# Dividing the `h + tanh(h)` sum of the FFN loop between VectorE and GpSimd by row group

A Trainium2 kernel in raw Bass, reviewed for correctness before it was run.

## The reference

~~~python
import numpy as np
import jax
import jax.numpy as jnp
def _softmax(x, axis=-1):
    return jax.nn.softmax(x, axis=axis)
def _gelu(x):
    return jax.nn.gelu(x, approximate=True)
def _silu(x):
    return jax.nn.silu(x)
def _sigmoid(x):
    return jax.nn.sigmoid(x)
def _layernorm(x, axis=-1, eps=1e-05):
    m = jnp.mean(x, axis=axis, keepdims=True)
    v = jnp.var(x, axis=axis, keepdims=True)
    return (x - m) / jnp.sqrt(v + eps)
def _scatter_add(tgt, idx, src, axis=0):
    return tgt.at[idx].add(src)
def _segment_sum(src, seg, n):
    return jax.ops.segment_sum(src, seg, n)
kernel_name = 'mk_gnn_ffn_d1_gnn_r32_e7085c'
def setup_inputs(seed: int=0):
    np.random.seed(seed)
    _w = jnp.asarray
    def _rec_inputs():
        import jax
        import jax.numpy as jnp
        _gk = jax.random.key(seed)
        x = -0.0002117 + 1 * jax.random.normal(jax.random.fold_in(_gk, 1), (3125, 256), jnp.float32)
        src = jax.random.randint(jax.random.fold_in(_gk, 2), (50000,), 0, 3125, jnp.int32)
        dst = jnp.minimum((3125 * jax.random.uniform(jax.random.fold_in(_gk, 3), (50000,)) ** 2.0).astype(jnp.int32), 99999)
        _o = jnp.argsort(dst, stable=True)
        src = src[_o]
        dst = dst[_o]
        edge_weight = jax.random.uniform(jax.random.fold_in(_gk, 12), (50000,), jnp.float32, 0.0, 0.999999)
        return (x, src, dst, edge_weight)
    x, src, dst, edge_weight = _rec_inputs()
    def _L0_gnn_setup():
        import jax, jax.numpy as jnp
        import numpy as np
        N = 3125
        E = 50000
        IN_FEATS = 256
        OUT_FEATS = 256
        EPS_WSUM = 1e-08
        EPS_NORM = 1e-12
        key = jax.random.key(seed)
        k1, k2, k3, k4, k5 = jax.random.split(key, 5)
        x = jax.random.normal(k1, (N, IN_FEATS), dtype=jnp.float32)
        edge_index = jax.random.randint(k2, (2, E), 0, N, dtype=jnp.int64)
        edge_weight = jax.random.uniform(k3, (E,), dtype=jnp.float32)
        lim = float(np.sqrt(6.0 / (IN_FEATS + OUT_FEATS)) * np.sqrt(2.0))
        W_self = jax.random.uniform(k4, (OUT_FEATS, IN_FEATS), dtype=jnp.float32, minval=-lim, maxval=lim)
        W_neigh = jax.random.uniform(k5, (OUT_FEATS, IN_FEATS), dtype=jnp.float32, minval=-lim, maxval=lim)
        bias = jnp.zeros((OUT_FEATS,), dtype=jnp.float32)
        return {'x': x, 'edge_index': edge_index, 'edge_weight': edge_weight, 'W_self': W_self, 'W_neigh': W_neigh, 'bias': bias}
    _L0_gnn_all = _L0_gnn_setup()
    _L0_gnn_in = {k: v for k, v in _L0_gnn_all.items() if k in ('W_self', 'W_neigh', 'bias')}
    del _L0_gnn_all
    def _L0_ffn_setup():
        import jax, jax.numpy as jnp
        import numpy as np
        C = 256
        EPS = 1e-05
        N_ITERS = 30
        def _layernorm(x, w, bias):
            mu = jnp.mean(x, axis=-1, keepdims=True)
            var = jnp.mean(jnp.square(x - mu), axis=-1, keepdims=True)
            return (x - mu) * jax.lax.rsqrt(var + EPS) * w + bias
        key = jax.random.key(seed)
        kx, kw, kb, klw, klb = jax.random.split(key, 5)
        x = jax.random.normal(kx, (8, 64, C), dtype=jnp.float32)
        bound = 1.0 / np.sqrt(C)
        W = jax.random.uniform(kw, (C, C), minval=-bound, maxval=bound, dtype=jnp.float32)
        b = jax.random.uniform(kb, (C,), minval=-bound, maxval=bound, dtype=jnp.float32)
        ln_w = jnp.ones((C,), dtype=jnp.float32)
        ln_b = jnp.zeros((C,), dtype=jnp.float32)
        return {'x': x, 'ln_w': ln_w, 'ln_b': ln_b, 'W': W, 'b': b}
    _L0_ffn_all = _L0_ffn_setup()
    _L0_ffn_in = {k: v for k, v in _L0_ffn_all.items() if k in ('ln_w', 'ln_b', 'W', 'b')}
    del _L0_ffn_all
    return {'x': x, 'src': src, 'dst': dst, 'edge_weight': edge_weight, 'L0_gnn_W_self': _L0_gnn_in['W_self'], 'L0_gnn_W_neigh': _L0_gnn_in['W_neigh'], 'L0_gnn_bias': _L0_gnn_in['bias'], 'L0_ffn_ln_w': _L0_ffn_in['ln_w'], 'L0_ffn_ln_b': _L0_ffn_in['ln_b'], 'L0_ffn_W': _L0_ffn_in['W'], 'L0_ffn_b': _L0_ffn_in['b']}
def reference(x, src, dst, edge_weight, L0_gnn_W_self, L0_gnn_W_neigh, L0_gnn_bias, L0_ffn_ln_w, L0_ffn_ln_b, L0_ffn_W, L0_ffn_b):
    import jax
    import jax.numpy as jnp
    def _L0_gnn_ref(x, edge_index, edge_weight, W_self, W_neigh, bias):
        import jax, jax.numpy as jnp
        import numpy as np
        N = 3125
        E = 50000
        IN_FEATS = 256
        OUT_FEATS = 256
        EPS_WSUM = 1e-08
        EPS_NORM = 1e-12
        row, col = (edge_index[0], edge_index[1])
        weighted = x[row] * edge_weight[:, None]
        num = jax.ops.segment_sum(weighted, col, num_segments=N)
        wsum = jax.ops.segment_sum(edge_weight, col, num_segments=N)
        wsum = jnp.maximum(wsum, EPS_WSUM)
        neigh = num / wsum[:, None]
        out = x @ W_self.T + neigh @ W_neigh.T + bias
        nrm = jnp.maximum(jnp.linalg.norm(out, axis=-1, keepdims=True), EPS_NORM)
        return out / nrm
    def _L0_ffn_ref(x, ln_w, ln_b, W, b):
        import jax, jax.numpy as jnp
        import numpy as np
        C = 256
        EPS = 1e-05
        N_ITERS = 30
        def _layernorm(x, w, bias):
            mu = jnp.mean(x, axis=-1, keepdims=True)
            var = jnp.mean(jnp.square(x - mu), axis=-1, keepdims=True)
            return (x - mu) * jax.lax.rsqrt(var + EPS) * w + bias
        def step(h, _):
            h = h + 0.01 * jnp.tanh(h)
            h = h * jax.nn.sigmoid(h)
            h = _layernorm(h, ln_w, ln_b)
            h = jnp.einsum('bsc,dc->bsd', h, W) + b
            return (h, None)
        x, _ = jax.lax.scan(step, x, None, length=N_ITERS)
        return x
    edge_index = jnp.stack([src, dst])
    x = x + _L0_gnn_ref(_layernorm(x, axis=-1), edge_index, edge_weight, L0_gnn_W_self, L0_gnn_W_neigh, L0_gnn_bias)
    x = x + _L0_ffn_ref(_layernorm(x, axis=-1)[None], L0_ffn_ln_w, L0_ffn_ln_b, L0_ffn_W, L0_ffn_b)[0]
    return x
_drawn_inputs = setup_inputs
def setup_inputs(seed=0):
    import zlib
    import numpy as np
    out = dict(_drawn_inputs(seed))
    spreads = {'L0_gnn_bias': (0.0, 0.732), 'L0_ffn_ln_w': (1.0, 0.2), 'L0_ffn_ln_b': (0.0, 0.1)}
    factors = {}
    for name, (base, spread) in spreads.items():
        noise = np.random.default_rng([zlib.crc32(name.encode()), seed]).standard_normal(out[name].shape)
        drawn = base * np.exp(spread * noise) if base else spread * noise
        out[name] = jnp.asarray(drawn.astype(out[name].dtype))
    for name, factor in factors.items():
        out[name] = (out[name] * factor).astype(out[name].dtype)
    return out
~~~

## The kernel before

This version passed the check below.

~~~python
from contextlib import ExitStack
import concourse.bass as bass
from concourse import mybir
F32 = mybir.dt.float32
F16 = mybir.dt.float16
I32 = mybir.dt.int32
ALU = mybir.AluOpType
ACT = mybir.ActivationFunctionType
AX_X = mybir.AxisListType.X
def gnn_ffn_kernel(nc, x, src, dst, edge_weight, w_self, w_neigh, gnn_bias, ln_w, ln_b, w_ffn, b_ffn, out):
    N, C = x.shape
    E = src.shape[0]
    STEPS = 30
    LN_EPS = 1e-5
    EPS_WSUM = 1e-8
    EPS_NORM = 1e-12
    Y_SCALE = 100.0
    P = 125
    NT = N // P
    PT = 128
    KC = C // 128
    GT = 5
    NG = NT // GT
    W = 64
    W_SHIFT = 6
    EG = 256
    RQ = 98
    GROUPS = 2 * RQ
    LAST = E - (GROUPS - 1) * EG
    SPAN = N + W
    RING = 28
    RG = RING // 2
    SEG = 4
    SEGS = RING // SEG
    BODIES = GROUPS // RG
    assert N == NT * P and NT == NG * GT and C == 256 and 0 < LAST <= EG and E >= EG
    assert NT * KC * P <= RING * C and GROUPS % RG == 0 and RING % SEG == 0 and 1 << W_SHIFT == W
    ln1_dram = nc.dram_tensor("ln1_scratch", [N, C], F32, kind="Internal").ap()
    with ExitStack() as ctx:
        def sb(name, shape, dt=F32):
            return ctx.enter_context(nc.sbuf_tensor(name, shape, dt))
        def sem(name):
            return ctx.enter_context(nc.semaphore(name))
        x_sb = sb("x_sb", [P, NT, C])
        y_sb = sb("y_sb", [P, NT, C])
        work = sb("work", [P, NT, C])
        gath = sb("gath", [128, RING, C])
        hT = gath[:, :, :].rearrange("p r c -> p (r c)").bitcast(F16)[:, 0:NT * KC * 2 * PT].rearrange(
            "p (t k s n) -> p t k s n", t=NT, k=KC, s=2)[:, :, :, :, 0:P]
        lnT = sb("lnT", [128, 2, KC, P])
        numT = sb("numT", [128, KC + 1, SPAN])
        h16 = numT[0:P, :, :].rearrange("p a c -> p (a c)").bitcast(F16)[:, 0:NT * 2 * C].rearrange(
            "p (s t c) -> p s t c", t=NT, s=2)
        iota_f = sb("iota_f", [128, SPAN])
        small_i = sb("small_i", [128, 2, EG], I32)
        rows_w = sb("rows_w", [128, 2, EG])
        rows_d = sb("rows_d", [128, 2, EG])
        rows_s = sb("rows_s", [128, 2, EG])
        src_i = sb("src_i", [128, 2, EG], I32)
        tab_cols = sb("tab_cols", [128, 4])
        tab_max = sb("tab_max", [128, 2])
        tab_int = sb("tab_int", [128, 2], I32)
        tab = sb("tab", [1, GROUPS, 2], I32)
        dstT = sb("dstT", [128, GROUPS + 1, 2])
        wT = sb("wT", [128, GROUPS + 1, 2])
        srcT = sb("srcT", [128, GROUPS * 2 + RING], I32)
        idx = sb("idx", [128, RING], I32)
        onehot = sb("onehot", [128, 2, 2, W])
        ident = sb("ident", [128, 128])
        ident16 = sb("ident16", [128, 128], F16)
        ones = sb("ones", [128, 128])
        w_raw = sb("w_raw", [128, 3, KC, C])
        w_fold = sb("w_fold", [128, KC, C])
        wT_all = sb("wT_all", [128, 4, KC, C])
        w16 = sb("w16", [128, 2, KC, C], F16)
        rowmean = sb("rowmean", [128, KC])
        lnw_bc = sb("lnw_bc", [128, C])
        bias_bc = sb("bias_bc", [P, C])
        bff_bc = sb("bff_bc", [P, C])
        lnb_col = sb("lnb_col", [128, KC])
        lnb_mat = sb("lnb_mat", [128, KC, P])
        st = sb("st", [P, NT, 6])
        mv = sb("mv", [P, NT, 2])
        rstd = sb("rstd", [P, NT])
        ssq = sb("ssq", [P, NT])
        sd = sb("sd", [P, NT])
        mhalf = sb("mhalf", [P, GT])
        var_step = sb("var_step", [P, NG, 4, GT])
        ZB = 5
        psA = ctx.enter_context(nc.psum_tensor("psA", [128, 3, 512], F32))
        psB = ctx.enter_context(nc.psum_tensor("psB", [128, ZB, 512], F32))
        s_dst = sem("dst_loaded")
        s_src = sem("src_loaded")
        s_wts = sem("edge_weights_loaded")
        s_x = [sem(f"x_loaded_{g}") for g in range(NG)]
        s_par = sem("parameters_loaded")
        s_ident = sem("ident_made")
        s_cst = sem("constants_made")
        s_dve = sem("vector_chain")
        s_act = sem("scalar_chain")
        s_tabT = sem("table_transposed")
        s_tabE = sem("table_evicted")
        s_stat0 = sem("x_stats_ready")
        s_ln1 = sem("ln1_made")
        s_ln1w = sem("ln1_in_dram")
        s_wTt = sem("weights_transposed")
        s_wTe = sem("weights_evicted")
        s_fold = sem("weights_folded")
        s_bff = sem("ffn_bias_product")
        s_xT = sem("ln1_transposed")
        s_xTe = sem("ln1T_evicted")
        s_self = sem("self_product")
        s_selfe = sem("self_evicted")
        s_idx = sem("indices_ready")
        s_g = [sem(f"gathered_{r}") for r in range(RING)]
        s_oh = sem("onehot_ready")
        s_go = sem("gathers_go")
        s_win = sem("window_product")
        s_num = sem("window_added")
        s_pad = sem("padding_made")
        s_xoh = sem("extra_onehot_ready")
        s_xwin = sem("extra_window_product")
        s_xnum = sem("extra_window_added")
        s_neigh = sem("neigh_ready")
        s_np = sem("neigh_product")
        s_gsum = sem("gnn_row_summed")
        s_ss = sem("row_squares_summed")
        s_var = sem("x_variance_ready")
        s_sd = sem("deviation_ready")
        s_rec = sem("x_rstd_ready")
        s_y = sem("rows_ready")
        s_tanh = sem("tanh_ready")
        s_u = sem("u_ready")
        s_silu = sem("silu_ready")
        s_w16 = sem("split_weights_ready")
        s_hi = sem("high_part_ready")
        s_lo = sem("low_part_ready")
        s_bn = sem("stats_ready")
        s_rstd = sem("rstd_ready")
        s_dev = sem("variance_chain")
        s_vare = sem("variance_ready")
        s_pool = sem("pool_chain")
        s_hT = sem("h_transposed")
        s_hTe = sem("hT_evicted")
        s_z = sem("ffn_product")
        s_res = sem("result_ready")
        s_out = sem("out_written")
        block = ctx.enter_context(nc.Block())
        x_dram = x.rearrange("(t p) c -> p t c", p=P)
        ln1_out = ln1_dram.rearrange("(t p) c -> p t c", p=P)
        out_dram = out.rearrange("(t p) c -> p t c", p=P)
        psT = psA[:, :, :].rearrange("p b c -> p (b c)").bitcast(F16).rearrange("p (m n) -> p m n", n=PT)
        PAIRS = [(0, 2), (2, 4), (4, 5)]
        NP = len(PAIRS)
        HI_ON_ACT = ()
        U_ON_POOL = ()
        K_END = STEPS * NG
        LAG = 4
        def rows_of(g):
            return slice(g * GT, (g + 1) * GT)
        def z_bank(g, n):
            return (g * NP + n) % ZB
        def before(k, g, d, start, end):
            if end and g - d >= 0:
                return None
            if start and g - d < 0:
                return None
            return k - d, (g - d) % NG
        def ffn_slots(eng, slot):
            for g in range(NG):
                slot(g, g, True, False)
            with eng.Fori(1, STEPS) as it:
                for g in range(NG):
                    slot(it * NG + g, g, False, False)
            for g in range(LAG):
                slot(K_END + g, g, False, True)
        def load_edges(eng, table, tile, s):
            full = table[0:RQ * EG].rearrange("(r k) -> r k", k=EG)
            eng.dma_start(tile[0:RQ, 0, :], full).then_inc(s, 16)
            rest = table[RQ * EG:(GROUPS - 1) * EG].rearrange("(r k) -> r k", k=EG)
            eng.dma_start(tile[0:RQ - 1, 1, :], rest).then_inc(s, 16)
            tail = table[(GROUPS - 1) * EG:E].rearrange("(a k) -> a k", a=1)
            eng.dma_start(tile[RQ - 1:RQ, 1, 0:LAST], tail).then_inc(s, 16)
        def fill_edges(eng, table, tile, s):
            fill = table[E - (EG - LAST):E].rearrange("(a k) -> a k", a=1)
            eng.dma_start(tile[RQ - 1:RQ, 1, LAST:EG], fill).then_inc(s, 16)
        @block.sync
        def _(sp):
            load_edges(sp, dst, small_i, s_dst)
            fill_edges(sp, dst, small_i, s_dst)
            for g in range(NG):
                sp.dma_start(x_sb[:, g * GT:(g + 1) * GT, :], x_dram[:, g * GT:(g + 1) * GT, :]).then_inc(s_x[g], 16)
            for m, w in enumerate((w_self, w_neigh, w_ffn)):
                sp.dma_start(w_raw[:, m, :, :], w.rearrange("(k p) c -> p k c", p=128)).then_inc(s_par, 16)
            sp.dma_start(lnw_bc[:], ln_w.rearrange("(a c) -> a c", a=1).broadcast_to([128, C])).then_inc(s_par, 16)
            sp.dma_start(bias_bc[:], gnn_bias.rearrange("(a c) -> a c", a=1).broadcast_to([P, C])).then_inc(s_par, 16)
            sp.dma_start(bff_bc[:], b_ffn.rearrange("(a c) -> a c", a=1).broadcast_to([P, C])).then_inc(s_par, 16)
            sp.dma_start(lnb_col[:], ln_b.rearrange("(k p) -> p k", p=128), allow_slow_non_contiguous=True).then_inc(s_par, 16)
            for g in range(NG):
                sp.wait_ge(s_ln1, (g + 1) * GT)
                sp.dma_start(ln1_out[:, g * GT:(g + 1) * GT, :], work[:, g * GT:(g + 1) * GT, :]).then_inc(s_ln1w, 16)
            for g in range(NG):
                sp.wait_ge(s_res, g + 1)
                sp.dma_start(out_dram[:, g * GT:(g + 1) * GT, :], y_sb[:, g * GT:(g + 1) * GT, :]).then_inc(s_out, 16)
            sp.wait_ge(s_out, 16 * NG)
            sp.wait_ge(s_ln1w, 16 * NG)
        @block.gpsimd
        def _(pool):
            nc.gpsimd.memset(ident[:], 0.0).then_inc(s_pool, 1)
            pool.wait_ge(s_pool, 1)
            nc.gpsimd.affine_select(out=ident[:], in_=ident[:], compare_op=ALU.not_equal, fill=1.0, base=0,
                                    pattern=[[-1, 128]], channel_multiplier=1).then_inc(s_ident, 1)
            nc.gpsimd.memset(ones[:], 1.0).then_inc(s_cst, 1)
            nc.gpsimd.iota(iota_f[:], pattern=[[1, SPAN]], base=0, channel_multiplier=0,
                           allow_small_or_imprecise_dtypes=True).then_inc(s_cst, 1)
            nc.gpsimd.memset(mhalf[:], -0.5).then_inc(s_cst, 1)
            nc.gpsimd.memset(numT[:], 0.0).then_inc(s_num, 1)
            pool.wait_ge(s_ln1w, 16 * NG)
            with pool.Fori(0, BODIES) as i:
                for seg in range(SEGS):
                    pool.wait_ge(s_idx, i * SEGS + (seg + 1))
                    pool.sem_inc(s_go, 1)
                    for r in range(seg * SEG, (seg + 1) * SEG):
                        nc.gpsimd.indirect_dma_start(
                            out=gath[:, r, :], out_offset=None, in_=ln1_dram[:, :],
                            in_offset=bass.IndirectOffsetOnAxis(ap=idx[:, r:r + 1], axis=0)).then_inc(s_g[r], 16)
            def low_part(k, g):
                pool.wait_ge(s_hi, k + 1)
                nc.gpsimd.tensor_tensor(h16[:, 1, rows_of(g), :], work[:, rows_of(g), :], h16[:, 0, rows_of(g), :],
                                        ALU.subtract).then_inc(s_lo, 1)
            def sum_u(k, g):
                if g in U_ON_POOL:
                    pool.wait_ge(s_tanh, k + 1)
                    nc.gpsimd.tensor_tensor(work[:, rows_of(g), :], work[:, rows_of(g), :], y_sb[:, rows_of(g), :],
                                            ALU.add).then_inc(s_u, 1)
            def rstd_of(k, g):
                pool.wait_ge(s_vare, k + 1)
                nc.gpsimd.tensor_tensor(rstd[:, rows_of(g)], var_step[:, g, 3, :], mhalf[:, :], ALU.pow).then_inc(s_rstd, 1)
            def slot(k, g, start, end):
                if not end:
                    sum_u(k, g)
                if b := before(k, g, 1, start, end):
                    low_part(*b)
                if b := before(k, g, 2, start, end):
                    rstd_of(*b)
            pool.wait_ge(s_cst, 3)
            pool.wait_ge(s_y, NG * NP)
            ffn_slots(pool, slot)
        @block.scalar
        def _(act):
            load_edges(act, src, src_i, s_src)
            fill_edges(act, src, src_i, s_src)
            act.wait_ge(s_dve, 1)
            load_edges(act, edge_weight, rows_w, s_wts)
            for g in range(NG):
                act.wait_ge(s_var, g + 1)
                nc.scalar.activation(sd[:, g * GT:(g + 1) * GT], rstd[:, g * GT:(g + 1) * GT], ACT.Sqrt).then_inc(s_sd, 1)
            for m in range(4):
                act.wait_ge(s_wTt, m + 1)
                nc.scalar.copy(wT_all[:, m, :, :], psB[:, m % 2, 0:KC * C].rearrange("p (k c) -> p k c", k=KC)).then_inc(s_wTe, 1)
            for t in range(NT):
                act.wait_ge(s_xT, t + 1)
                if t >= 2:
                    act.wait_ge(s_self, t - 1)
                nc.scalar.copy(lnT[:, t % 2, :, :], psA[:, t % 2, 0:KC * P].rearrange("p (k n) -> p k n", k=KC)).then_inc(s_xTe, 1)
            for t in range(NT):
                act.wait_ge(s_gsum, t + 1)
                nc.scalar.activation(work[:, t, :], y_sb[:, t, :], ACT.Square, accum_out=ssq[:, t:t + 1]).then_inc(s_ss, 1)
            act.wait_ge(s_ss, NT)
            nc.scalar.activation(sd[:, :], ssq[:, :], ACT.Sqrt).then_inc(s_sd, 1)
            act.wait_ge(s_dve, 4)
            nc.scalar.activation(sd[:, :], rstd[:, :], ACT.Sqrt).then_inc(s_sd, 1)
            def evict(k, g):
                act.wait_ge(s_hT, k + 1)
                nc.scalar.copy(hT[:, rows_of(g), :, :, :].rearrange("p j k s n -> p (j k s) n"),
                               psT[:, 0:GT * KC * 2, 0:P]).then_inc(s_hTe, 1)
            def tanh_rows(k, g):
                act.wait_ge(s_y, k * NP + NP)
                nc.scalar.activation(work[:, rows_of(g), :], y_sb[:, rows_of(g), :], ACT.Tanh, scale=1.0 / Y_SCALE).then_inc(s_tanh, 1)
            def silu_rows(k, g):
                act.wait_ge(s_u, k + 1)
                nc.scalar.activation(work[:, rows_of(g), :], work[:, rows_of(g), :], ACT.Silu, scale=1.0 / Y_SCALE).then_inc(s_silu, 1)
            def high_part(k, g):
                if g in HI_ON_ACT:
                    act.wait_ge(s_silu, k + 1)
                    nc.scalar.copy(h16[:, 0, rows_of(g), :], work[:, rows_of(g), :]).then_inc(s_hi, 1)
            def slot(k, g, start, end):
                if not end:
                    tanh_rows(k, g)
                if b := before(k, g, 1, start, end):
                    silu_rows(*b)
                if b := before(k, g, 3, start, end):
                    evict(*b)
                if b := before(k, g, 1, start, end):
                    high_part(*b)
            act.wait_ge(s_sd, NG + 2)
            ffn_slots(act, slot)
        @block.vector
        def _(dve):
            nc.vector.memset(rows_w[:], 0.0).then_inc(s_dve, 1)
            nc.vector.memset(srcT[:], 0).then_inc(s_tabE, 1)
            nc.vector.memset(dstT[:, GROUPS, :], 0.0).then_inc(s_pad, 1)
            nc.vector.memset(wT[:, GROUPS, :], 0.0).then_inc(s_pad, 1)
            nc.vector.memset(tab_max[:], 0.0).then_inc(s_xnum, 1)
            dve.wait_ge(s_dst, 64)
            nc.vector.tensor_copy(rows_d[0:RQ, :, :], small_i[0:RQ, :, :]).then_inc(s_tabE, 1)
            dve.wait_ge(s_tabE, 2)
            nc.vector.tensor_reduce(tab_cols[0:RQ, 0:2], rows_d[0:RQ, :, :], AX_X, ALU.min).then_inc(s_tabE, 1)
            nc.vector.tensor_reduce(tab_max[0:RQ, :], rows_d[0:RQ, :, :], AX_X, ALU.max).then_inc(s_tabE, 1)
            dve.wait_ge(s_tabE, 4)
            nc.vector.tensor_tensor(tab_int[0:RQ, :], tab_max[0:RQ, :], tab_cols[0:RQ, 0:2], ALU.subtract).then_inc(s_tabE, 1)
            for q in range(2):
                nc.vector.tensor_scalar(rows_d[0:RQ, q, :], rows_d[0:RQ, q, :], tab_cols[0:RQ, q:q + 1], None,
                                        ALU.subtract).then_inc(s_tabE, 1)
            dve.wait_ge(s_tabE, 7)
            nc.vector.tensor_scalar(small_i[0:RQ, 0, 0:2], tab_int[0:RQ, :], W_SHIFT, None,
                                    ALU.arith_shift_right).then_inc(s_tabE, 1)
            dve.wait_ge(s_tabE, 8)
            nc.vector.tensor_scalar(tab_cols[0:RQ, 2:4], small_i[0:RQ, 0, 0:2], 1.0, None, ALU.add).then_inc(s_tabE, 1)
            dve.wait_ge(s_src, 64)
            nc.vector.tensor_copy(rows_s[0:RQ, :, :], src_i[0:RQ, :, :]).then_inc(s_tabE, 1)
            def x_stats(g):
                tiles = range(g * GT, (g + 1) * GT)
                dve.wait_ge(s_x[g], 16)
                for t in tiles:
                    nc.vector.bn_stats(st[:, t, :], x_sb[:, t, :]).then_inc(s_stat0, 1)
                dve.wait_ge(s_stat0, g * 2 * GT + GT)
                for t in tiles:
                    nc.vector.bn_aggr(mv[:, t, :], st[:, t, :]).then_inc(s_stat0, 1)
                dve.wait_ge(s_stat0, (g + 1) * 2 * GT)
                nc.vector.tensor_scalar(rstd[:, g * GT:(g + 1) * GT], mv[:, g * GT:(g + 1) * GT, 1], LN_EPS, None,
                                        ALU.add).then_inc(s_var, 1)
            def x_scale(g):
                dve.wait_ge(s_sd, g + 1)
                nc.vector.reciprocal(ssq[:, g * GT:(g + 1) * GT], sd[:, g * GT:(g + 1) * GT]).then_inc(s_rec, 1)
                dve.wait_ge(s_rec, g + 1)
                for t in range(g * GT, (g + 1) * GT):
                    nc.vector.tensor_scalar(work[:, t, :], x_sb[:, t, :], mv[:, t, 0:1], ssq[:, t:t + 1],
                                            ALU.subtract, ALU.mult).then_inc(s_ln1, 1)
            x_stats(0)
            per = GROUPS * 2
            dve.wait_ge(s_tabT, 1)
            nc.vector.tensor_copy(srcT[:, 0:per].rearrange("p (g h) -> p h g", h=2),
                                  psA[:, 0, 0:per].rearrange("p (h g) -> p h g", h=2)).then_inc(s_tabE, 1)
            dve.wait_ge(s_tabT, 2)
            nc.vector.tensor_copy(dstT[:, 0:GROUPS, :].rearrange("p g h -> p h g"),
                                  psA[:, 1, 0:per].rearrange("p (h g) -> p h g", h=2)).then_inc(s_tabE, 1)
            dve.wait_ge(s_tabT, 3)
            nc.vector.tensor_copy(tab[:, :, :].rearrange("p g a -> p a g"), psB[0:1, 0, 0:2 * GROUPS].rearrange("p (a g) -> p a g", a=2)).then_inc(s_tabE, 1)
            dve.wait_ge(s_tabT, 4)
            nc.vector.tensor_copy(wT[:, 0:GROUPS, :].rearrange("p g h -> p h g"),
                                  psB[:, 1, 0:per].rearrange("p (h g) -> p h g", h=2)).then_inc(s_tabE, 1)
            dve.wait_ge(s_tabE, 14)
            for seg in range(SEGS):
                a = seg * SEG
                nc.vector.tensor_copy(idx[:, a:a + SEG], srcT[:, a:a + SEG]).then_inc(s_idx, 1)
            for g in range(NG):
                if g + 1 < NG:
                    x_stats(g + 1)
                x_scale(g)
            dve.wait_ge(s_par, 7 * 16)
            for k in range(KC):
                nc.vector.tensor_tensor(w_fold[:, k, :], w_raw[:, 2, k, :], lnw_bc[:, :], ALU.mult).then_inc(s_fold, 1)
            dve.wait_ge(s_fold, KC)
            nc.vector.tensor_reduce(rowmean[:, :], w_fold[:, :, :], AX_X, ALU.add).then_inc(s_fold, 1)
            dve.wait_ge(s_fold, KC + 1)
            nc.vector.tensor_scalar(tab_max[:, :], rowmean[:, :], 1.0 / C, None, ALU.mult).then_inc(s_fold, 1)
            dve.wait_ge(s_fold, KC + 2)
            for k in range(KC):
                nc.vector.tensor_scalar(w_fold[:, k, :], w_fold[:, k, :], tab_max[:, k:k + 1], Y_SCALE * float(C) ** 0.5,
                                        ALU.subtract, ALU.mult).then_inc(s_fold, 1)
            for k in range(KC):
                nc.vector.tensor_copy(lnb_mat[:, k, :], lnb_col[:, k:k + 1].broadcast_to([128, P])).then_inc(s_fold, 1)
            dve.wait_ge(s_wTe, 4)
            nc.vector.tensor_copy(w16[:, 0, :, :], wT_all[:, 3, :, :]).then_inc(s_w16, 1)
            dve.wait_ge(s_w16, 1)
            nc.vector.tensor_tensor(w16[:, 1, :, :], wT_all[:, 3, :, :], w16[:, 0, :, :], ALU.subtract).then_inc(s_w16, 1)
            nc.vector.tensor_copy(ident16[:, :], ident[:, :]).then_inc(s_w16, 1)
            dve.wait_ge(s_bff, 1)
            nc.vector.tensor_tensor(bff_bc[:, :], bff_bc[:, :], psB[0:P, 0, 0:C], ALU.add).then_inc(s_fold, 1)
            dve.wait_ge(s_fold, KC + 2 + 2 * KC + 1)
            nc.vector.tensor_scalar(bff_bc[:, :], bff_bc[:, :], Y_SCALE, None, ALU.mult).then_inc(s_fold, 1)
            for t in range(NT):
                dve.wait_ge(s_self, t + 1)
                nc.vector.tensor_tensor(y_sb[:, t, :], psB[0:P, (t + 1) % 2, 0:C], bias_bc[:, :], ALU.add).then_inc(s_selfe, 1)
            extra = dve.alloc_register("vector_extra_windows")
            column = dve.alloc_register("window_column")
            entry = [dve.alloc_register(f"vector_entry_{n}") for n in range(2 * RG)]
            dve.reg_mov(extra, 0)
            def make_onehot(o, g, k, s):
                for h in range(2):
                    nc.vector.tensor_scalar(o[:, h, :], iota_f[:, 0:W] if k is None else iota_f[:, bass.ds(k * W, W)],
                                            dstT[:, bass.ds(g, 1), h], wT[:, bass.ds(g, 1), h],
                                            ALU.is_equal, ALU.mult).then_inc(s, 1)
            def add_window(at, slot, s):
                cols = numT[:, :, bass.ds(at, W)]
                nc.vector.tensor_tensor(cols, cols, psB[:, slot, 0:(KC + 1) * W].rearrange("p (c w) -> p c w", w=W),
                                        ALU.add).then_inc(s, 1)
            dve.wait_ge(s_pad, 2)
            dve.wait_ge(s_cst, 3)
            make_onehot(onehot[:, 0, :, :], 0, None, s_oh)
            with dve.Fori(0, BODIES) as i:
                dve.load(entry, tab[0:1, bass.ds(i * RG, RG), :].rearrange("a g b -> a (g b)"))
                for j in range(RG):
                    g = i * RG + j
                    make_onehot(onehot[:, (j + 1) % 2, :, :], g + 1, None, s_oh)
                    dve.wait_ge(s_win, g + 1)
                    dve.wait_ge(s_num, g + 1)
                    dve.wait_ge(s_xnum, dve.snap(extra, min_val=0, max_val=GROUPS * SPAN // W) + 1)
                    add_window(dve.snap(entry[2 * j], min_val=0, max_val=N - 1), j % 2, s_num)
                    count = dve.snap(entry[2 * j + 1], min_val=1, max_val=SPAN // W)
                    with dve.If(count > 1):
                        dve.reg_add(column, entry[2 * j], W)
                        with dve.Fori(1, count) as k:
                            done = dve.snap(extra, min_val=0, max_val=GROUPS * SPAN // W)
                            make_onehot(onehot[:, j % 2, :, :], g, k, s_xoh)
                            dve.wait_ge(s_num, g + 2)
                            dve.wait_ge(s_xnum, done + 1)
                            dve.wait_ge(s_xwin, done + 1)
                            add_window(dve.snap(column, min_val=0, max_val=N - 1), j % 2, s_xnum)
                            dve.reg_add(column, column, W)
                            dve.reg_add(extra, extra, 1)
                    if j % 2:
                        a = (j // 2) * SEG
                        nc.vector.tensor_copy(idx[:, a:a + SEG],
                                              srcT[:, bass.ds((i + 1) * RING + a, SEG)]).then_inc(s_idx, 1)
            dve.wait_ge(s_idx, SEGS * (BODIES + 1))
            nc.vector.tensor_scalar(numT[:, KC, 0:N], numT[:, KC, 0:N], EPS_WSUM, None, ALU.max).then_inc(s_neigh, 1)
            dve.wait_ge(s_neigh, 1)
            nc.vector.reciprocal(numT[:, KC, 0:N], numT[:, KC, 0:N]).then_inc(s_neigh, 1)
            dve.wait_ge(s_neigh, 2)
            for k in range(KC):
                nc.vector.tensor_tensor(numT[:, k, 0:N], numT[:, k, 0:N], numT[:, KC, 0:N], ALU.mult).then_inc(s_neigh, 1)
            for t in range(NT):
                dve.wait_ge(s_np, t + 1)
                nc.vector.tensor_tensor(y_sb[:, t, :], psB[0:P, t % 2, 0:C], y_sb[:, t, :], ALU.add).then_inc(s_gsum, 1)
            dve.wait_ge(s_sd, NG + 1)
            nc.vector.tensor_scalar(rstd[:, :], sd[:, :], EPS_NORM, None, ALU.max).then_inc(s_dve, 1)
            dve.wait_ge(s_dve, 2)
            nc.vector.reciprocal(ssq[:, :], rstd[:, :]).then_inc(s_dve, 1)
            dve.wait_ge(s_dve, 3)
            for t in range(NT):
                nc.vector.scalar_tensor_tensor(out=x_sb[:, t, :], in0=y_sb[:, t, :], scalar=ssq[:, t:t + 1],
                                               in1=x_sb[:, t, :], op0=ALU.mult, op1=ALU.add).then_inc(s_neigh, 1)
            for t in range(NT):
                dve.wait_ge(s_neigh, 2 + KC + t + 1)
                nc.vector.bn_stats(st[:, t, :], x_sb[:, t, :]).then_inc(s_neigh, 1)
            dve.wait_ge(s_neigh, 2 + KC + 2 * NT)
            for t in range(NT):
                nc.vector.bn_aggr(mv[:, t, :], st[:, t, :]).then_inc(s_neigh, 1)
            dve.wait_ge(s_neigh, 2 + KC + 3 * NT)
            nc.vector.tensor_scalar(rstd[:, :], mv[:, :, 1], LN_EPS, None, ALU.add).then_inc(s_dve, 1)
            dve.wait_ge(s_sd, NG + 2)
            nc.vector.reciprocal(ssq[:, :], sd[:, :]).then_inc(s_dve, 1)
            dve.wait_ge(s_dve, 5)
            nc.vector.tensor_scalar(ssq[:, :], ssq[:, :], Y_SCALE, None, ALU.mult).then_inc(s_dve, 1)
            dve.wait_ge(s_dve, 6)
            for t in range(NT):
                ins = nc.vector.tensor_scalar(y_sb[:, t, :], x_sb[:, t, :], mv[:, t, 0:1], ssq[:, t:t + 1],
                                              ALU.subtract, ALU.mult)
                if t % GT + 1 in [b for _, b in PAIRS]:
                    ins.then_inc(s_y, 1)
            def sum_u(k, g):
                if g not in U_ON_POOL:
                    dve.wait_ge(s_tanh, k + 1)
                    nc.vector.tensor_tensor(work[:, rows_of(g), :], work[:, rows_of(g), :], y_sb[:, rows_of(g), :],
                                            ALU.add).then_inc(s_u, 1)
            def high_part(k, g):
                if g in HI_ON_ACT:
                    return
                dve.wait_ge(s_silu, k + 1)
                nc.vector.tensor_copy(h16[:, 0, rows_of(g), :], work[:, rows_of(g), :]).then_inc(s_hi, 1)
            def stats(k, g):
                dve.wait_ge(s_silu, k + 1)
                for t in range(g * GT, (g + 1) * GT):
                    nc.vector.bn_stats(st[:, t, :], work[:, t, :]).then_inc(s_bn, 1)
            def differences(k, g):
                sg = st[:, rows_of(g), :]
                dve.wait_ge(s_bn, k * GT + GT)
                nc.vector.tensor_tensor(var_step[:, g, 0, :], sg[:, :, 1], sg[:, :, 4], ALU.subtract).then_inc(s_dev, 1)
                nc.vector.scalar_tensor_tensor(out=var_step[:, g, 1, :], in0=sg[:, :, 2], scalar=C * LN_EPS, in1=sg[:, :, 5],
                                               op0=ALU.add, op1=ALU.add).then_inc(s_dev, 1)
            def square(k, g):
                dve.wait_ge(s_dev, k * 3 + 1)
                nc.vector.scalar_tensor_tensor(out=var_step[:, g, 2, :], in0=var_step[:, g, 0, :], scalar=C / 4.0, in1=var_step[:, g, 0, :],
                                               op0=ALU.mult, op1=ALU.mult).then_inc(s_dev, 1)
            def variance(k, g):
                dve.wait_ge(s_dev, k * 3 + 3)
                nc.vector.tensor_tensor(var_step[:, g, 3, :], var_step[:, g, 2, :], var_step[:, g, 1, :], ALU.add).then_inc(s_vare, 1)
            def next_rows(k, g, n):
                a, b = PAIRS[n]
                dve.wait_ge(s_z, k * NP + (n + 1))
                for j in range(a, b):
                    ins = nc.vector.scalar_tensor_tensor(
                        out=y_sb[:, g * GT + j, :], in0=psB[0:P, z_bank(g, n), (j - a) * C:(j - a + 1) * C],
                        scalar=rstd[:, g * GT + j:g * GT + j + 1], in1=bff_bc[:, :], op0=ALU.mult, op1=ALU.add)
                ins.then_inc(s_y, 1)
            def slot(k, g, start, end):
                b2, b3 = before(k, g, 2, start, end), before(k, g, LAG, start, end)
                if b2:
                    differences(*b2)
                if b3:
                    dve.wait_ge(s_rstd, b3[0] + 1)
                    next_rows(*b3, 0)
                if b2:
                    square(*b2)
                if b3:
                    next_rows(*b3, 1)
                if b2:
                    variance(*b2)
                if b3:
                    next_rows(*b3, 2)
                if not end:
                    sum_u(k, g)
                if b := before(k, g, 1, start, end):
                    high_part(*b)
                if b := before(k, g, 1, start, end):
                    stats(*b)
            ffn_slots(dve, slot)
            for g in range(NG):
                dve.wait_ge(s_y, (K_END + g + 1) * NP)
                nc.vector.scalar_tensor_tensor(out=y_sb[:, rows_of(g), :], in0=y_sb[:, rows_of(g), :], scalar=1.0 / Y_SCALE,
                                               in1=x_sb[:, rows_of(g), :], op0=ALU.mult, op1=ALU.add).then_inc(s_res, 1)
        @block.tensor
        def _(pe):
            def transpose(o, i, n):
                return nc.tensor.transpose(o, i, ident[0:n, 0:n])
            pe.wait_ge(s_ident, 1)
            pe.wait_ge(s_tabE, 10)
            for table, o, s in ((rows_s, psA[:, 0, :], None), (rows_d, psA[:, 1, :], None)):
                for h in range(2):
                    for q in range(2):
                        at = h * GROUPS + q * RQ
                        mm = transpose(o[:, at:at + RQ], table[0:RQ, q, h * 128:(h + 1) * 128], RQ)
                mm.then_inc(s_tabT, 1)
            for c in range(4):
                mm = transpose(psB[0:1, 0, c * RQ:(c + 1) * RQ], tab_cols[0:RQ, c:c + 1], RQ)
            mm.then_inc(s_tabT, 1)
            pe.wait_ge(s_wts, 48)
            for h in range(2):
                for q in range(2):
                    at = h * GROUPS + q * RQ
                    mm = transpose(psB[:, 1, at:at + RQ], rows_w[0:RQ, q, h * 128:(h + 1) * 128], RQ)
            mm.then_inc(s_tabT, 1)
            pe.wait_ge(s_par, 7 * 16)
            pe.wait_ge(s_tabE, 14)
            for m in range(4):
                if m >= 2:
                    pe.wait_ge(s_wTe, m - 1)
                if m == 3:
                    pe.wait_ge(s_fold, KC + 2 + 2 * KC)
                for ki in range(KC):
                    for ko in range(KC):
                        w = w_raw[:, m, ko, ki * 128:(ki + 1) * 128] if m < 3 else w_fold[:, ko, ki * 128:(ki + 1) * 128]
                        mm = transpose(psB[:, m % 2, ki * C + ko * 128:ki * C + (ko + 1) * 128], w, 128)
                mm.then_inc(s_wTt, 1)
            pe.wait_ge(s_wTe, 4)
            for k in range(KC):
                mm = nc.tensor.matmul(psB[0:P, 0, 0:C], lnb_mat[:, k, :], wT_all[:, 2, k, :], start=(k == 0), stop=(k == KC - 1))
            mm.then_inc(s_bff, 1)
            pe.wait_ge(s_ln1, NT)
            for t in range(NT + 1):
                if t < NT:
                    if t >= 2:
                        pe.wait_ge(s_xTe, t - 1)
                    for k in range(KC):
                        mm = transpose(psA[:, t % 2, k * P:(k + 1) * P], work[:, t, k * 128:(k + 1) * 128], P)
                    mm.then_inc(s_xT, 1)
                if t >= 1:
                    n = t - 1
                    pe.wait_ge(s_xTe, n + 1)
                    if n == 1:
                        pe.wait_ge(s_fold, KC + 2 + 2 * KC + 1)
                    if n >= 2:
                        pe.wait_ge(s_selfe, n - 1)
                    for k in range(KC):
                        mm = nc.tensor.matmul(psB[0:P, (n + 1) % 2, 0:C], lnT[:, n % 2, k, :], wT_all[:, 0, k, :],
                                              start=(k == 0), stop=(k == KC - 1))
                    mm.then_inc(s_self, 1)
            pe.wait_ge(s_selfe, NT)
            pe.wait_ge(s_cst, 3)
            extra = pe.alloc_register("tensor_extra_windows")
            entry = [pe.alloc_register(f"tensor_entry_{n}") for n in range(2 * RG)]
            pe.reg_mov(extra, 0)
            def window(j, s):
                for c in range(KC + 1):
                    for h in range(2):
                        rows = gath[:, 2 * j + h, c * 128:(c + 1) * 128] if c < KC else ones[:, :]
                        mm = nc.tensor.matmul(psB[:, j % 2, c * W:(c + 1) * W], rows, onehot[:, j % 2, h, :],
                                              start=(h == 0), stop=(h == 1))
                mm.then_inc(s, 1)
            pe.wait_ge(s_num, 1)
            with pe.Fori(0, BODIES) as i:
                pe.load(entry, tab[0:1, bass.ds(i * RG, RG), :].rearrange("a g b -> a (g b)"))
                for j in range(RG):
                    g = i * RG + j
                    for h in range(2):
                        pe.wait_ge(s_g[2 * j + h], i * 16 + 16)
                    pe.wait_ge(s_oh, g * 2 + 2)
                    window(j, s_win)
                    count = pe.snap(entry[2 * j + 1], min_val=1, max_val=SPAN // W)
                    with pe.If(count > 1):
                        with pe.Fori(1, count) as k:
                            pe.wait_ge(s_xoh, pe.snap(extra, min_val=0, max_val=GROUPS * SPAN // W) * 2 + 2)
                            window(j, s_xwin)
                            pe.reg_add(extra, extra, 1)
            pe.wait_ge(s_neigh, 2 + KC)
            for t in range(NT):
                if t >= 2:
                    pe.wait_ge(s_gsum, t - 1)
                for k in range(KC):
                    mm = nc.tensor.matmul(psB[0:P, t % 2, 0:C], numT[:, k, t * P:(t + 1) * P], wT_all[:, 1, k, :],
                                          start=(k == 0), stop=(k == KC - 1))
                mm.then_inc(s_np, 1)
            pe.wait_ge(s_gsum, NT)
            def transposes(k, g):
                pe.wait_ge(s_lo, k + 1)
                for j in range(GT):
                    for c in range(KC):
                        for part in range(2):
                            mm = nc.tensor.transpose(psT[:, (j * KC + c) * 2 + part, 0:P],
                                                     h16[:, part, g * GT + j, c * 128:(c + 1) * 128],
                                                     ident16[0:P, 0:P])
                mm.then_inc(s_hT, 1)
            def products(k, g):
                pe.wait_ge(s_hTe, k + 1)
                for n, (a, b) in enumerate(PAIRS):
                    pe.wait_ge(s_y, k * NP + (n + 1 + NG * NP - ZB))
                    for j in range(a, b):
                        terms = [(c, hp, wp) for c in range(KC) for hp, wp in ((0, 0), (0, 1), (1, 0))]
                        for c, hp, wp in terms:
                            mm = nc.tensor.matmul(psB[0:P, z_bank(g, n), (j - a) * C:(j - a + 1) * C],
                                                  hT[:, g * GT + j, c, hp, :], w16[:, wp, c, :],
                                                  start=((c, hp, wp) == terms[0]), stop=((c, hp, wp) == terms[-1]))
                    mm.then_inc(s_z, 1)
            def slot(k, g, start, end):
                if b := before(k, g, 2, start, end):
                    if c := before(k, g, 3, start, end):
                        pe.wait_ge(s_hTe, c[0] + 1)
                    transposes(*b)
                if b := before(k, g, 3, start, end):
                    products(*b)
            pe.wait_ge(s_w16, 3)
            ffn_slots(pe, slot)
_INS = ['x', 'src', 'dst', 'edge_weight', 'L0_gnn_W_self', 'L0_gnn_W_neigh', 'L0_gnn_bias', 'L0_ffn_ln_w',
        'L0_ffn_ln_b', 'L0_ffn_W', 'L0_ffn_b']
def kernel(**inputs):
    import numpy as _np
    import concourse.bacc as _bacc
    from concourse import mybir as _mybir
    from concourse.bass_utils import run_bass_kernel_spmd as _run
    nc = _bacc.Bacc("TRN2", target_bir_lowering=False, num_devices=1)
    arrays, args = {}, []
    for name in _INS:
        a = _np.ascontiguousarray(inputs[name])
        arrays[f"in_{name}_dram"] = a
        args.append(nc.dram_tensor(f"in_{name}_dram", a.shape, _mybir.dt.from_np(a.dtype), kind="ExternalInput").ap())
    out = nc.dram_tensor("out_0_dram", inputs['x'].shape, _mybir.dt.float32, kind="ExternalOutput").ap()
    gnn_ffn_kernel(nc, *args, out)
    r = _run(nc, [arrays], core_ids=[0])
    return r.results[0]["out_0_dram"]
~~~

## The change

Each FFN iteration adds `tanh(h)` to `h` for five row groups, and until now VectorE did all five sums. VectorE also carries the fp16 high part, the statistics and the result rows, so groups 1 and 3 are handed to GpSimd through the existing `U_ON_POOL` switch. GpSimd performs the same fp32 add on the same slices, waits on the same `s_tanh` and raises the same `s_u`. ScalarE's Silu step keeps its wait unchanged.

~~~diff
--- before.py
+++ after.py
@@ -152,9 +152,9 @@
         psT = psA[:, :, :].rearrange("p b c -> p (b c)").bitcast(F16).rearrange("p (m n) -> p m n", n=PT)
         PAIRS = [(0, 2), (2, 4), (4, 5)]
         NP = len(PAIRS)
         HI_ON_ACT = ()
-        U_ON_POOL = ()
+        U_ON_POOL = (1, 3)
         K_END = STEPS * NG
         LAG = 4
         def rows_of(g):
             return slice(g * GT, (g + 1) * GT)
~~~

## The check

The check is the build for the chip, then a run in the instruction-level simulator with its race detector on. The run must end, and the outputs must be finite and agree with the reference within bounds. The ways it can end:

A. it passes
B. a data race: two accesses to the same memory (SBUF, PSUM or DRAM) that nothing orders, a PSUM bank conflict among them
C. a semaphore race: a wait that different increments can meet, or an increment or clear that is not ordered with a wait and can change what the wait sees
D. deadlock or hang: instructions wait on each other for ever, whether the build finds the cycle, the simulator stops, or the run times out
E. NaN or inf turns up in an output or on the way
F. wrong values: finite, but they differ from the reference by more than the check allows
G. a read of memory that was never written or still holds another tile's data, or an access out of bounds
H. the build refuses the kernel: no space, an operand or instruction that the hardware rules do not allow, or a check of the builder such as low-precision accumulation
I. the chip stops the program with an error

## The review, before the run

With NT = 25 and GT = 5, NG is 5. `sum_u` for g = 0, 2, 4 stays on VectorE and g = 1, 3 moves to GpSimd. Below, k is the running slot number.

**Counts.** Each k still gives exactly one increment of `s_u`, 150 in all. `if g in U_ON_POOL` and `if g not in U_ON_POOL` are complementary and g is a Python integer inside `Fori`. The totals match `act.wait_ge(s_u, k + 1)`.

**Who raises `s_u`, and in what order.** This is the place that deserves the least trust. One counter now has two producers, and `silu_rows(k)` takes the value k + 1 to mean that sum k is done. That holds only if the increments come in order of k.

- Start, k = 0 and 1. VectorE's sum 0 waits for `s_tanh` >= 1. GpSimd's sum 1 waits for `s_y` >= 15 and `s_tanh` >= 2.
- ScalarE's slot 1 runs `tanh_rows(1)` before `silu_rows(0)`, so `s_tanh` can be 2 before ScalarE reaches its wait for `s_u` >= 1.
- In slot 0 GpSimd has no `low_part`, because `before` returns None, so nothing holds its sum 1 behind VectorE's sum 0. Either increment can make `s_u` equal 1.
- If GpSimd's comes first, Silu rewrites `work` for group 0 while VectorE is still adding into it.
- VectorE at even k, then GpSimd at k + 1, later on. GpSimd's slot k holds `low_part(k-1)`, which waits for `s_hi` >= k. VectorE issues `high_part(k-1)` after `sum_u(k)`. This direction is ordered once k >= 2.
- GpSimd at k = 1 or 3 (mod 5), then VectorE at k + 1. VectorE's slot k + 1 waits for `s_rstd` >= k - 2. That is raised by GpSimd's `rstd_of(k-3)` in slot k - 1, before its sum k.
- The `s_z` wait reaches back only to `low_part(k-2)`, also in slot k - 1. `high_part(k-1)` waits for Silu k - 1, which needs only `s_u` >= k.
- `tanh_rows(k+1)` precedes `silu_rows(k)` in ScalarE's order. VectorE's increment for k + 1 can therefore meet the wait meant for GpSimd's sum k. This recurs for two of the five groups in every iteration.

In likely timing VectorE wins at the start, since the GpSimd page of the Trainium skill puts a two-input elementwise op at about half VectorE's speed. VectorE's sum k + 1 also tends to come late, behind `high_part` and `stats`. The values may well come out right, but that is timing and not an ordering, and the race detector is on.

**Other buffers.**
- `y_sb`: GpSimd reads rows g, and `next_rows(k)` overwrites them in slot k + 4. That write waits for `s_rstd` and `s_z`, both of which follow GpSimd's later `low_part(k)`. Safe.
- `work`: the next `tanh_rows` on the group waits for `s_y`, which follows products, transposes and `s_lo`. Safe apart from the `s_u` hand-off.
- `h16`, `hT`, `psT` and `psB` keep their accesses and waits. No PSUM operand moves to GpSimd.

**Deadlock.** GpSimd now waits for tanh k before `low_part(k-1)`. Tanh k needs `next_rows(k-5)`, which needs `rstd_of(k-5)` from GpSimd's slot k - 3 and products from PE's slot k - 2. All of these lie behind, so no cycle forms.

**Build.** GpSimd already runs a `tensor_tensor` that reads the same fp32 slices of `work`, and the GpSimd page times an fp32 `tensor_tensor` add, so the op, shape and dtype should be legal.

**Numerics.** This is one fp32 add per element. The operands are finite and were written before use.

**Initialisation and bounds.** The slices are the same as before.

The remaining doubt is the form of the report. The detector could name `s_u` itself, or the resulting conflict on `work` between Silu and a sum. It might also follow only the executed order and stay quiet.

Chances: A 12%, B 9%, C 74%, D 2%, E 0.5%, F 1%, G 0.5%, H 0.5%, I 0.5%.

Forecast: C

## The result

The version failed with a semaphore race.

~~~text
SemaphoreRace: Activation (I-453) waits for semaphore $172 u_ready >= 1, which can be met by DVE (I-2084) (incremented it to 1) and also by Pool (I-226) (incremented it to 2): on hardware the wait may pass after either.
~~~

## The repair

A later version passed the same check. Against the failing version:

~~~diff
--- before.py
+++ after.py
@@ -130,10 +130,10 @@
         s_rec = sem("x_rstd_ready")
         s_y = sem("rows_ready")
         s_tanh = sem("tanh_ready")
-        s_u = sem("u_ready")
+        s_u = [sem(f"u_ready_{g}") for g in range(NG)]
         s_silu = sem("silu_ready")
         s_w16 = sem("split_weights_ready")
-        s_hi = sem("high_part_ready")
+        s_hi = [sem(f"high_part_ready_{g}") for g in range(NG)]
         s_lo = sem("low_part_ready")
         s_bn = sem("stats_ready")
         s_rstd = sem("rstd_ready")
@@ -152,7 +152,7 @@
         psT = psA[:, :, :].rearrange("p b c -> p (b c)").bitcast(F16).rearrange("p (m n) -> p m n", n=PT)
         PAIRS = [(0, 2), (2, 4), (4, 5)]
         NP = len(PAIRS)
-        HI_ON_ACT = ()
+        HI_ON_ACT = (0, 2)
         U_ON_POOL = (1, 3)
         K_END = STEPS * NG
         LAG = 4
@@ -225,14 +225,14 @@
                             out=gath[:, r, :], out_offset=None, in_=ln1_dram[:, :],
                             in_offset=bass.IndirectOffsetOnAxis(ap=idx[:, r:r + 1], axis=0)).then_inc(s_g[r], 16)
             def low_part(k, g):
-                pool.wait_ge(s_hi, k + 1)
+                pool.wait_ge(s_hi[g], k + (NG - g))
                 nc.gpsimd.tensor_tensor(h16[:, 1, rows_of(g), :], work[:, rows_of(g), :], h16[:, 0, rows_of(g), :],
                                         ALU.subtract).then_inc(s_lo, 1)
             def sum_u(k, g):
                 if g in U_ON_POOL:
                     pool.wait_ge(s_tanh, k + 1)
                     nc.gpsimd.tensor_tensor(work[:, rows_of(g), :], work[:, rows_of(g), :], y_sb[:, rows_of(g), :],
-                                            ALU.add).then_inc(s_u, 1)
+                                            ALU.add).then_inc(s_u[g], NG)
             def rstd_of(k, g):
                 pool.wait_ge(s_vare, k + 1)
                 nc.gpsimd.tensor_tensor(rstd[:, rows_of(g)], var_step[:, g, 3, :], mhalf[:, :], ALU.pow).then_inc(s_rstd, 1)
@@ -278,12 +278,12 @@
                 act.wait_ge(s_y, k * NP + NP)
                 nc.scalar.activation(work[:, rows_of(g), :], y_sb[:, rows_of(g), :], ACT.Tanh, scale=1.0 / Y_SCALE).then_inc(s_tanh, 1)
             def silu_rows(k, g):
-                act.wait_ge(s_u, k + 1)
+                act.wait_ge(s_u[g], k + (NG - g))
                 nc.scalar.activation(work[:, rows_of(g), :], work[:, rows_of(g), :], ACT.Silu, scale=1.0 / Y_SCALE).then_inc(s_silu, 1)
             def high_part(k, g):
                 if g in HI_ON_ACT:
                     act.wait_ge(s_silu, k + 1)
-                    nc.scalar.copy(h16[:, 0, rows_of(g), :], work[:, rows_of(g), :]).then_inc(s_hi, 1)
+                    nc.scalar.copy(h16[:, 0, rows_of(g), :], work[:, rows_of(g), :]).then_inc(s_hi[g], NG)
             def slot(k, g, start, end):
                 if not end:
                     tanh_rows(k, g)
@@ -464,12 +464,12 @@
                 if g not in U_ON_POOL:
                     dve.wait_ge(s_tanh, k + 1)
                     nc.vector.tensor_tensor(work[:, rows_of(g), :], work[:, rows_of(g), :], y_sb[:, rows_of(g), :],
-                                            ALU.add).then_inc(s_u, 1)
+                                            ALU.add).then_inc(s_u[g], NG)
             def high_part(k, g):
                 if g in HI_ON_ACT:
                     return
                 dve.wait_ge(s_silu, k + 1)
-                nc.vector.tensor_copy(h16[:, 0, rows_of(g), :], work[:, rows_of(g), :]).then_inc(s_hi, 1)
+                nc.vector.tensor_copy(h16[:, 0, rows_of(g), :], work[:, rows_of(g), :]).then_inc(s_hi[g], NG)
             def stats(k, g):
                 dve.wait_ge(s_silu, k + 1)
                 for t in range(g * GT, (g + 1) * GT):
~~~

## Which parts matter

Each of these was run through the same check:

- only the part of the repair at lines 155 to 155 (from `HI_ON_ACT = ()`) of the failing version: failed with a semaphore race, as before
- only the part of the repair at lines 286 to 286 (from `nc.scalar.copy(h16[:, 0, rows_of(g), :], work[:, rows_of(g), :]).then_`) of the failing version: failed with a semaphore race, as before
- the repair without its part at lines 155 to 155 (from `HI_ON_ACT = ()`) of the failing version: passed the check

## Why

**The fault.** `U_ON_POOL = (1, 3)` gives the counter `s_u` two producers. VectorE raises it after the sums of groups 0, 2 and 4, and GpSimd raises it after groups 1 and 3. Both use `.then_inc(s_u, 1)`. ScalarE still reads the total as a slot number: `act.wait_ge(s_u, k + 1)`. That reading is sound only if the increments come in order of k. With one producer, VectorE's own program order gave that. With two, something must order VectorE and GpSimd.

**The message.** Only `silu_rows` waits on `s_u`, and the value 1 means k = 0. VectorE's first increment is its sum for k = 0, and GpSimd's first is its sum for k = 1. These are the two increments named, DVE to 1 and Pool to 2.

Nothing orders the pair:
- In slot 0 GpSimd issues no sum, and `before` returns None, so it runs no `low_part` either.
- In slot 1 its `sum_u` comes first and waits only for `s_tanh` >= 2.
- ScalarE's slot 1 runs `tanh_rows(1)` ahead of `silu_rows(0)`, so `s_tanh` reaches 2 without any Silu or VectorE sum.

If GpSimd's increment came first, `s_u` would be 1 and Silu 0 could start on `work` rows that VectorE may still be adding into. In the simulated run VectorE came first, and the tool objected that either could have.

**Later slots.** A VectorE sum k followed by a GpSimd sum k + 1 is ordered from k = 2 on, through `low_part(k-1)` and `high_part(k-1)`. A GpSimd sum k followed by a VectorE sum k + 1 is not: the waits in VectorE's slot k + 1 before its sum reach back only to GpSimd's slot k - 1. By the code this gap recurs for groups 1 and 3. The tool printed only the first wait, so no run shows the recurring one.

**What removes it.** `s_u` becomes a list with one semaphore per group. The sums raise `s_u[g]` by NG on whichever engine owns the group, and Silu runs `act.wait_ge(s_u[g], k + (NG - g))`. For k = 5m + g the wait value is 5m + 5. Counting m from 0, the m-th sum of that group brings the counter to exactly 5(m + 1). Each semaphore has one producing engine, and its next increment needs the next trip's tanh, which ScalarE issues after this Silu. That makes the wait depend on the right sum, so the repair cures the fault and does not merely quiet the check. The step of NG lets the wait stay linear in k inside `Fori`.

**What has nothing to do with it.** `HI_ON_ACT = (0, 2)` moves high parts to ScalarE and plays no part. Alone it still ended in a semaphore race, and the repair without it passed. The `nc.scalar.copy` line alone also changed nothing, because it never executes while `HI_ON_ACT` is empty.

The `s_hi` split serves that new assignment. In the failing version only VectorE raised `s_hi`. By the code, splitting `s_u` alone should suffice, but that was not run: the passing run without line 155 still carried the split of `s_hi`.

**Not settled.** How often the increments would really swap on hardware is not shown, nor whether any output value would change.

## On a chip

It could do harm: if GpSimd's increment arrived first, Silu could rewrite group 0 of `work` while VectorE was still adding into it, and values could be wrong. This rests on the code and on "Trainium Architecture — The Big Picture" of the Trainium skill, which says that engines run independently and are ordered only by semaphores. The simulated run had the intended order for the pair named, so actual damage is not shown.

## The review in hindsight

The review was right. The step that decided it was asking who raises `s_u` once two engines do, and then looking for any wait that orders VectorE's sum 0 before GpSimd's sum 1. It found that `tanh_rows(1)` precedes `silu_rows(0)` and that slot 0 has no `low_part`, and concluded "Either increment can make `s_u` equal 1." The message names that pair and that wait.

Checking that the increments still totalled 150 would not have found this; the review went on from the totals to their order. It also separated likely timing from ordering. The report bears that out, since DVE did come first.

One flaw of wording: "VectorE at even k, then GpSimd at k + 1" should speak of g = 0 or 2. The owner follows `g in U_ON_POOL`, and with five groups the parity of k and of g differ on every second trip: k = 6 is group 1, on GpSimd. The conclusion does not depend on it.

## What to carry to other kernels

When work counted by one semaphore is shared between two engines, matching totals do not prove the order. For each wait, find the code that forces the increments into the order the wait value assumes. Check the first trips separately, because a guard that skips early stages can remove the only wait that ordered the engines. If no such order exists, give each producer or each work group its own semaphore, recompute the wait value per trip, and check each new wait in the same way.
